# A change to a kernel

A Trainium2 kernel in raw Bass. Each change is traced through the code before it is run; then its result is given, and at the end why.

## The inputs

From the reference program:

~~~python
kernel_name = 'mk_recurrent_d1_jaxref_r4_19575c'
_drawn_inputs = setup_inputs
def setup_inputs(seed: int=0):
    np.random.seed(seed)
    _w = jnp.asarray
    def _L0_attn_setup():
        import jax, jax.numpy as jnp
        import numpy as np
        def soft_clamp(x, lo, hi, sharpness):
            c = (hi + lo) / 2.0
            r = (hi - lo) / 2.0
            xn = (x - c) / (r + 1e-08)
            return jnp.tanh(xn * sharpness) / sharpness * r + c
        key = jax.random.key(seed)
        ks = jax.random.split(key, 7)
        B, L, D, N = (2, 512, 256, 16)
        x = jax.random.normal(ks[0], (B, L, D), dtype=jnp.float32)
        Wdt = jax.random.normal(ks[1], (D, D), dtype=jnp.float32) * 0.02
        bdt = jnp.full((D,), -2.0, dtype=jnp.float32)
        WB = jax.random.normal(ks[2], (N, D), dtype=jnp.float32) * (1.0 / np.sqrt(D))
        WC = jax.random.normal(ks[3], (N, D), dtype=jnp.float32) * (1.0 / np.sqrt(D))
        A_log = jax.random.normal(ks[4], (D, N), dtype=jnp.float32) * 0.1
        Dp = jnp.full((D,), 0.1, dtype=jnp.float32)
        return {'x': x, 'Wdt': Wdt, 'bdt': bdt, 'WB': WB, 'WC': WC, 'A_log': A_log, 'Dp': Dp}
    _L0_attn_in = _L0_attn_setup()
    def _L0_ffn_setup():
        import jax, jax.numpy as jnp
        import numpy as np
        import math
        N_EXP = 8
        TOP_K = 2
        CAPACITY_FACTOR = 1.25
        def _capacity(num_tokens):
            cap = math.floor(TOP_K * CAPACITY_FACTOR * num_tokens / N_EXP)
            cap += cap % 2
            return int(cap)
        key = jax.random.key(seed)
        k1, k2, k3, k4 = jax.random.split(key, 4)
        B, C, d = (4, 256, 256)
        x = jax.random.normal(k1, (B, C, d), dtype=jnp.float32)
        w_g = jax.random.normal(k2, (d, N_EXP), dtype=jnp.float32) * 0.02
        c_fc = jax.random.normal(k3, (N_EXP, d, 4 * d), dtype=jnp.float32) * 0.02
        c_proj = jax.random.normal(k4, (N_EXP, 4 * d, d), dtype=jnp.float32) * 0.02
        return {'x': x, 'w_g': w_g, 'c_fc': c_fc, 'c_proj': c_proj}
    _L0_ffn_in = _L0_ffn_setup()
    _d = {'L0_attn_x': _L0_attn_in['x'], 'L0_attn_Wdt': _L0_attn_in['Wdt'], 'L0_attn_bdt': _L0_attn_in['bdt'], 'L0_attn_WB': _L0_attn_in['WB'], 'L0_attn_WC': _L0_attn_in['WC'], 'L0_attn_A_log': _L0_attn_in['A_log'], 'L0_attn_Dp': _L0_attn_in['Dp'], 'L0_ffn_w_g': _L0_ffn_in['w_g'], 'L0_ffn_c_fc': _L0_ffn_in['c_fc'], 'L0_ffn_c_proj': _L0_ffn_in['c_proj']}
    _x0 = _d['L0_attn_x']
    _d['L0_attn_x'] = jax.random.normal(jax.random.fold_in(jax.random.key(seed), 1), (4, 1024, 256), dtype=_x0.dtype)
    del _x0
    return _d
def setup_inputs(seed=0):
    import zlib
    import numpy as np
    out = dict(_drawn_inputs(seed))
    spreads = {'L0_attn_bdt': (-2.0, 0.6), 'L0_attn_Dp': (0.10000000149011612, 0.6)}
    factors = {'L0_attn_Wdt': 8.0, 'L0_attn_A_log': 8.0}
    for name, (base, spread) in spreads.items():
        noise = np.random.default_rng([zlib.crc32(name.encode()), seed]).standard_normal(out[name].shape)
        drawn = base * np.exp(spread * noise) if base else spread * noise
        out[name] = jnp.asarray(drawn.astype(out[name].dtype))
    for name, factor in factors.items():
        out[name] = (out[name] * factor).astype(out[name].dtype)
    return out
~~~

## The kernel

This version passes the check below. Parts that the changes do not touch are left out, as marked.

~~~python
from contextlib import ExitStack
import concourse.bass as bass
from concourse import mybir
NB, NT, D, NS = 4, 1024, 256, 16
NE, CAP, FF = 8, 1280, 1024
P = 128
DH = D // P
TOK = NB * NT
TILES = TOK // P
CH = NT // P
HALF = 64
NHALF = NT // HALF
BLK = 16
NBLK = NT // BLK
BPB = P // BLK
QUAD = 4
QPB = BLK // QUAD
RING = 2 * BLK
# ... lines 19 to 27 stand in the diff
DT_LO, DT_HI, SHARP = 0.001, 0.1, 0.5
DT_C, DT_R = (DT_HI + DT_LO) / 2, (DT_HI - DT_LO) / 2
# ... lines 30 to 36 stand in the diff
    ctx = ExitStack()
    with ctx:
        def sb(name, shape, dt=f32):
# ... lines 40 to 47 stand in the diff
        ident = sb("ident", [P, P])
        ones = sb("ones", [P, P])
        bsum = sb("bsum", [P, P])
        winmask = sb("winmask", [P, 8])
        zeros = sb("zeros", [P, 2 * D])
# ... lines 53 to 55 left out
        a16 = sb("a16", [P, DH * NS])
        be = sb("be", [P, NT, 2])
        ccol = sb("ccol", [P, BLK + NT])
# ... lines 59 to 66 stand in the diff
        def take(n):
            at[0] += n
            assert at[0] <= ARENA, at[0]
            return arena[:, at[0] - n:at[0]]
        SD = NB * DH * HALF
        tanhb = take(2 * P * HALF).rearrange("p (f s t) -> p f s t", f=2, t=HALF)
        stage = take(2 * 2 * SD).rearrange("p (f w s) -> p f w s", f=2, w=2)
        da = take(RING * P).rearrange("p (t d) -> p t d", d=P)
        ur = take(RING * P).rearrange("p (t d) -> p t d", d=P)
        hr = take(RING * P).rearrange("p (t d) -> p t d", d=P)
        win = take(BLK * NG * WIN).rearrange("p (t c g) -> p t c g", g=NG, c=WIN)
        xt = take(DH * TS).rearrange("p (k s) -> p k s", k=DH)
# ... lines 79 to 86 stand in the diff
        vv = take(P)
        junk = take(2 * P).rearrange("p (f d) -> p f d", f=2)
# ... lines 89 to 96 left out
        at2 = [0]
        def lay(n):
            at2[0] += n
            assert at2[0] <= ARENA, at2[0]
            return arena[:, at2[0] - n:at2[0]]
        xnat = lay(TILES * D).rearrange("p (b i d) -> p b i d", b=NB, i=CH)
        xnT = lay(CH * DH * NB * P).rearrange("p (i k b t) -> p i k b t", i=CH, k=DH, b=NB)
        spl = lay(CH * DH * NB * P).rearrange("p (i k m) -> p i k m", i=CH, k=DH)
# ... lines 105 to 111 stand in the diff
        wdt_sb = lay(DH * D).rearrange("p (k m) -> p k m", k=DH)
        wb_sb = lay(DH * 32).rearrange("p (k m) -> p k m", k=DH)
        wc_sb = lay(DH * 32).rearrange("p (k m) -> p k m", k=DH)
# ... lines 115 to 119 left out
        JT = TILES
# ... lines 121 to 130 left out
        keepm = lay(NE * 2 * JT).rearrange("p (e k j) -> p e k j", e=NE, k=2)
        lows = lay(P)
        top = lay(2 * JT).rearrange("p (k j) -> p k j", k=2)
# ... lines 134 to 145 stand in the diff
            assert at3[0] <= ARENA, at3[0]
            return arena[:, at3[0] - n:at3[0]]
        GR = 4
        xl = end(2 * GR * D).rearrange("p (f g d) -> p f g d", f=2, g=GR)
        yl = end(2 * GR * D).rearrange("p (f g d) -> p f g d", f=2, g=GR)
        g0 = end(2 * GR * D).rearrange("p (f g d) -> p f g d", f=2, g=GR)
        g1 = end(2 * GR * D).rearrange("p (f g d) -> p f g d", f=2, g=GR)
# ... lines 153 to 155 left out
        ps = [ctx.enter_context(nc.psum_tensor(f"ps{i}", [P, 512], f32)) for i in range(8)]
        ld_x = [sem(f"ld_x{k}") for k in range(CH)]
        ld_w = sem("ld_w")
        ld_v = sem("ld_v")
        memz = sem("memz")
        padz = sem("padz")
# ... lines 162 to 165 left out
        xn_ready = sem("xn_ready")
# ... lines 167 to 172 left out
        sp_ready = sem("sp_ready")
# ... lines 174 to 184 left out
        dxn_ready = sem("dxn_ready")
        dx_done = [sem(f"dx_done{k}") for k in range(2)]
        lg_ps = sem("lg_ps")
        rt_in = sem("rt_in")
# ... lines 189 to 191 left out
        gap_exp = sem("gap_exp")
        route_ready = sem("route_ready")
# ... lines 194 to 200 stand in the diff
        h_ready = sem("h_ready")
        q_ready = sem("q_ready")
# ... lines 203 to 206 left out
        ta_ps = sem("ta_ps")
# ... lines 208 to 211 left out
        tanh_done = sem("tanh_done")
        stage_in = sem("stage_in")
# ... lines 214 to 219 left out
        decay_ready = sem("decay_ready")
        y_out = sem("y_out")
        dx_in = sem("dx_in")
        xrow_in = sem("xrow_in")
        xt_tp = sem("xt_tp")
        xt_in = sem("xt_in")
        mm1_ps = sem("mm1_ps")
        gelu_done = sem("gelu_done")
# ... lines 228 to 233 stand in the diff
        fin_y = [sem(f"fin_y{k}") for k in range(2)]
        fin_g = [sem(f"fin_g{k}") for k in range(2)]
        f_half = sem("f_half")
        f_ready = sem("f_ready")
# ... lines 238 to 246 left out
        for i in range(TPE):
            work += [("up", i, j, 4) for j in range(FC // 2)] + [("turn", i, 0, 1)] + [("down", i, c, 8) for c in range(2)]
        total = sum(w[3] for w in work)
        by_quad, n = [[] for _ in range(P // QUAD)], 0
# ... lines 251 to 256 stand in the diff
            for i in range(CH):
                sp.dma_start(xnat[:, :, i, :], xn_tok[:, :, i, :]).then_inc(ld_x[i], 16)
            sp.dma_start(wdt_sb, wdtT.rearrange("(k p) m -> p k m", p=P)).then_inc(ld_w, 16)
            sp.dma_start(wb_sb, wb.rearrange("(k p) m -> p k m", p=P)).then_inc(ld_w, 16)
            sp.dma_start(wc_sb, wc.rearrange("(k p) m -> p k m", p=P)).then_inc(ld_w, 16)
            sp.dma_start(wg_sb, w_g.rearrange("(k p) m -> p k m", p=P)).then_inc(ld_w, 16)
# ... lines 263 to 274 stand in the diff
                sp.wait_ge(fst_ready, i + 1)
                for h in range(2):
                    sp.dma_start(feed[2 * i + h, :, 0, :].rearrange("p (g t) -> p g t", t=HALF),
                                 dtc[:, i % 2].rearrange("p (g h t) -> p h g t", h=2, t=HALF)[:, h]).then_inc(fst_done[i % 2], 16)
                sp.dma_start(feed[2 * i:2 * i + 2, :, 1, :].rearrange("h p s -> p h s"),
                             dxc[:, i % 2].rearrange("p (h s) -> p h s", h=2)).then_inc(fst_done[i % 2], 16)
            sp.dma_start(feed[NHALF, :, 0, :], dtc[:, 1, 0:SD]).then_inc(fst_done[0], 16)
            sp.dma_start(feed[NHALF, :, 1, :], dxc[:, 1, 0:SD]).then_inc(fst_done[0], 16)
            sp.wait_ge(fst_done[0], 48 * CH // 2 + 32)
            sp.wait_ge(fst_done[1], 48 * CH // 2)
# ... lines 285 to 317 stand in the diff
                        sp.wait_ge(tanh_done, m * 2 + f + 1)
# ... lines 319 to 329 stand in the diff
            sp.wait_ge(decay_ready, NHALF + 1)
            sp.wait_ge(ta_ps, NT // QUAD + 1)
            sp.wait_ge(y_out, 16 * (NBLK + 2) + 1)
            for i in range(CH):
                if i >= 2:
# ... lines 335 to 340 stand in the diff
            sp.wait_ge(o_ready, CH)
# ... lines 342 to 349 stand in the diff
            n = [0]
            def made(ins):
                n[0] += 1
                ins.then_inc(consts, 1)
            g.memset(zeros[:, :], 0.0).then_inc(memz, 1)
# ... lines 355 to 360 left out
            made(g.memset(dtbias[:, :], -DT_C * SHARP / (DT_R + 1e-8)))
            made(g.memset(lows, 1.0))
# ... lines 363 to 369 stand in the diff
            pk = pick[:, :, :].rearrange("p t (g n) -> p t g n", g=NG)
            made(g.affine_select(out=pk, in_=pk, compare_op=ALU.not_equal, fill=1.0, base=0,
                                 pattern=[[-NG, BLK], [-1, NG], [0, NS]], channel_multiplier=1))
            q4 = bsum[:, :].rearrange("p (b c) -> p b c", b=NB)
            made(g.affine_select(out=q4, in_=q4, compare_op=ALU.is_ge, fill=0.0, base=0,
                                 pattern=[[-32, NB], [0, 32]], channel_multiplier=1))
# ... lines 376 to 387 left out
            for i in range(CH + 3):
# ... lines 389 to 391 left out
                if i >= 3:
# ... lines 393 to 414 stand in the diff
                pool.wait_ge(m_ready, count)
                g.tensor_tensor(sv[:, slot, 1:2], mx, neghalf[:, 0:1], ALU.pow).then_inc(s_ready, 1)
            def windows(half, ccols, count, blk):
                pool.wait_ge(s_ready, count)
                g.tensor_tensor(cs, ccols, sv[:, half * BLK:(half + 1) * BLK, 1], ALU.mult).then_inc(cs_ready, 1)
                pool.wait_ge(cs_ready, blk)
# ... lines 421 to 445 stand in the diff
            links = [0]
# ... lines 447 to 488 left out
            v.tensor_scalar(a16[:, :], alog, -1.0 / 16.0, None, ALU.mult).then_inc(a_ready, 1)
            hops = [0]
            def hop(ins):
                hops[0] += 1
                ins.then_inc(rt_chain, 1)
# ... lines 494 to 500 stand in the diff
                hop(v.tensor_reduce(out=top[:, k, :], in_=cur.rearrange("p e j -> p j e"), axis=AX.X, op=ALU.max))
                hop(v.tensor_tensor(tmp, cur, top[:, k, :].unsqueeze(1).broadcast_to([P, NE, JT]), ALU.is_equal))
# ... lines 503 to 517 left out
            hop(v.tensor_tensor(inc, inc, tot, ALU.subtract))
            hop(v.tensor_tensor(inc, inc, ps[7][:, :].rearrange("p (e k j) -> p e k j", e=NE, k=2), ALU.add))
# ... lines 520 to 534 stand in the diff
                v.tensor_copy(dsb, ps[5][:, P:2 * P]).then_inc(e_chain, 1)
                dve.wait_ge(e_chain, i + 1)
                v.scalar_tensor_tensor(be[:, cols, 1], ps[5][:, 0:P], 1.0 / CLAMP ** 2, dsb, ALU.mult, ALU.mult).then_inc(e_used, 1)
            dve.wait_ge(bc_sb, CH)
            for i in range(CH):
# ... lines 540 to 547 left out
                v.tensor_tensor(dxc[:, i % 2].rearrange("p (t b k) -> p k b t", b=NB, k=DH),
                                dtc[:, i % 2].rearrange("p (k b t) -> p k b t", k=DH, b=NB), xnT[:, i], ALU.mult).then_inc(fst_ready, 1)
# ... lines 550 to 556 stand in the diff
            dve.wait_ge(loop_go, 5)
            for s_, c_ in ((T_ready, BLK), (v_ready, BLK), (ac_ready, BLK), (m_ready, BLK), (h_ready, BLK), (q_ready, BLK)):
                dve.sem_inc(s_, c_)
# ... lines 560 to 595 left out
            def last_product(i):
# ... lines 597 to 600 left out
                v.tensor_tensor(sl[:, f], sl[:, f], yl[:, f], ALU.mult).then_inc(f_mul, 1)
                dve.wait_ge(f_mul, i + 1)
                if i >= 2:
                    dve.wait_ge(o_out[f], 16 * (i // 2))
# ... lines 605 to 611 stand in the diff
                    v.tensor_scalar(fm[:, f, b, :], g0[:, f, b, :], wsel[:, 0, b * CH + i:b * CH + i + 1], None,
                                    ALU.mult).then_inc(f_half, 1)
                for b in range(NB):
                    dve.wait_ge(f_half, NB * i + b + 1)
                    v.scalar_tensor_tensor(fm[:, f, b, :], g1[:, f, b, :], wsel[:, 1, b * CH + i:b * CH + i + 1],
                                           fm[:, f, b, :], ALU.mult, ALU.add).then_inc(f_ready, 1)
# ... lines 618 to 621 left out
        def _(act):
# ... lines 623 to 629 left out
            act.wait_ge(consts, CONSTS)
            a.activation(alog, alog, ACT.Tanh, scale=0.1).then_inc(a_tanh, 1)
# ... lines 632 to 637 stand in the diff
                    last = a.activation(xnT[:, i, k].rearrange("p b t -> p (b t)"), ps[TURN_BANKS[i % 2][k]][:, :], ACT.Copy)
                last.then_inc(xt_sb, 1)
            turned(0)
            for i in range(CH):
# ... lines 642 to 646 left out
                for k in range(DH):
                    a.activation(rel[:, i % 2, k, :], ps[2 + k][:, :], ACT.Relu, bias=bdt_sb[:, k:k + 1])
                    last = a.activation(spl[:, i, k, :], ps[2 + k][:, :], ACT.Abs, bias=bdt_sb[:, k:k + 1])
                last.then_inc(z_used, 1)
                act.wait_ge(z_used, i + 1)
                link(a.activation(spl[:, i], spl[:, i], ACT.Exp, scale=-1.0))
                a.activation(spl[:, i], spl[:, i], ACT.Ln, bias=1.0).then_inc(sp_half, 1)
# ... lines 654 to 659 stand in the diff
                if i + 2 < CH:
                    soft_clamp(i + 2)
                if i == 0:
# ... lines 663 to 672 stand in the diff
            act.sem_inc(da_done, 2)
# ... lines 674 to 702 stand in the diff
                a.activation(ysb, ps[3][:, 0:P], ACT.Copy).then_inc(y_sb, 1)
            with act.Fori(0, CH) as m:
                for g in range(BPB):
# ... lines 706 to 709 left out
                    for q in range(QPB):
# ... lines 711 to 724 left out
                        for kind, i, j, _ in by_quad[g * QPB + q]:
                            if kind == "up":
                                if j == 0:
                                    act.wait_ge(mm2_ps, m * (TPE * 2) + (i * 2 + 1))
                                act.wait_ge(mm1_ps, m * (TPE * FC // 2) + (i * FC // 2 + j + 2))
                                a.activation(hid[:, 2 * j:2 * j + 2, :].rearrange("p c s -> p (c s)"), ps[4 + j % 2][:, :],
                                             ACT.Gelu).then_inc(gelu_done, 1)
                            elif kind == "turn":
                                act.wait_ge(xt_tp, m * TPE + (i + 2))
# ... lines 734 to 740 stand in the diff
                        if g % 4 == 0 and q == 0:
                            act.wait_ge(stage_in, m * 32 + (16 * (f + 2)))
                            act.wait_ge(ta_ps, m * (P // QUAD) + (f * (HALF // QUAD) + 1))
                        last = tanh_ops(1 - f, 2 * (QPB * (g % 4) + q), 2)
# ... lines 745 to 757 left out
        def _(pe):
# ... lines 759 to 770 left out
            for i in range(CH):
# ... lines 772 to 789 left out
                for b in range(NB):
                    j = b * CH + i
                    for k in range(DH):
                        last = t.matmul(ps[6][:, j * NE:(j + 1) * NE], xnT[:, i, k, b, :], wg_sb[:, k, :],
                                        start=k == 0, stop=k == DH - 1)
                if i == CH - 1:
                    last.then_inc(lg_ps, 1)
            pe.wait_ge(rt_in, 1)
# ... lines 798 to 803 stand in the diff
                    pe.wait_ge(e_used, i)
                for b in range(NB):
                    for k in range(DH):
                        t.matmul(ps[5][32 * b:32 * b + 32, 0:P], ones[:, 0:32], sq[:, k, b * P:(b + 1) * P],
# ... lines 808 to 813 stand in the diff
            pe.sem_inc(mm1_ps, 1)
            pe.sem_inc(mm2_ps, 1)
            pe.sem_inc(y_done, 1)
            pe.sem_inc(ta_ps, 1)
            def turn_rows(n):
                for k in range(DH):
# ... lines 820 to 832 stand in the diff
                pe.wait_ge(dx_in, (n + 1) * 16)
                t.matmul(ps[3][:, 0:P], ident[:, :], dxt, start=True, stop=False)
                for j in range(BLK):
                    last = t.matmul(ps[3][:, 0:P], win[:, j, BLK - 1 - j:2 * BLK - 1 - j, :].rearrange("p c g -> p (c g)"), hr[:, half * BLK + j, :],
# ... lines 837 to 839 left out
            with pe.Fori(0, CH) as m:
                for g in range(BPB):
# ... lines 842 to 845 left out
                    for q in range(QPB):
# ... lines 847 to 858 left out
                        for kind, i, j, _ in by_quad[g * QPB + q]:
                            if kind == "up":
# ... lines 861 to 864 left out
                                pe.wait_ge(gelu_done, m * (TPE * FC // 2) + (i * FC // 2 + j + 1))
                                for c in range(2):
                                    for k in range(DH):
                                        last = t.matmul(ps[4 + j % 2][:, c * TS:(c + 1) * TS],
                                                        wf[:, k, (2 * j + c) * P:(2 * j + c + 1) * P], xt[:, k, :],
# ... lines 870 to 876 stand in the diff
                                    if i == 0:
                                        pe.wait_ge(wp_in, m * 16 + 16)
                                    pe.wait_ge(gelu_done, m * (TPE * FC // 2) + ((i + 1) * FC // 2 + 2))
                                    pe.wait_ge(ye_sb, m * TPE + (i + 1))
                                for k in range(FC):
                                    last = t.matmul(ps[7][:, j * D:(j + 1) * D], hid[:, k, j * P:(j + 1) * P], wp[:, k, :],
# ... lines 883 to 923 left out
~~~

## The check

Each version is built for the chip and then run in the instruction-level simulator with its race detector on. The run must end, and the outputs must be finite and agree with the reference within bounds. A version can fail by a data race, a semaphore race, a deadlock, NaN or inf, wrong values, a read of memory that it has not written, or a refusal by the build. The simulator fills memory that was never written with NaN and refuses most reads of bytes that still belong to an earlier tile.

## Change 1, to the kernel above

~~~diff
--- before.py
+++ after.py
@@ -19,9 +19,8 @@
 SLOTS = NE * CAP
 TS = 256
 TPE = CAP // TS
-PADROWS = 2 * TS
-TRASH = SLOTS + PADROWS
-XE_ROWS = TRASH + 2 * TOK
+SC = SLOTS // P
+EC = CAP // P
 YPAD = 2 * BLK
 FC = FF // P
 CLAMP = 20.0
@@ -30,7 +29,7 @@
 WIN = 2 * BLK - 1
 NG = NB * DH
 TURN_BANKS = ((0, 1), (5, 7))
-CONSTS = 20
+CONSTS = 22
 def build(nc, x, wdtT, bdt, wb, wc, a_log, dpar, w_g, c_fc, c_proj, out):
     f32, bf16, i32 = mybir.dt.float32, mybir.dt.bfloat16, mybir.dt.int32
     ALU, ACT, AX = mybir.AluOpType, mybir.ActivationFunctionType, mybir.AxisListType
@@ -40,8 +39,8 @@
             return ctx.enter_context(nc.sbuf_tensor(name, shape, dt))
         def sem(name):
             return ctx.enter_context(nc.semaphore(name))
-        xe = nc.dram_tensor("xe", (XE_ROWS, D), f32, kind="Internal").ap()
-        ye = nc.dram_tensor("ye", (SLOTS, D), f32, kind="Internal").ap()
+        xnd = nc.dram_tensor("xnd", (TOK + P, D), f32, kind="Internal").ap()
+        moe = nc.dram_tensor("moe", (2 * TOK + P, D), f32, kind="Internal").ap()
         feed = nc.dram_tensor("feed", (NHALF + 1, P, 2, NB * DH * HALF), f32, kind="Internal").ap()
         dx = nc.dram_tensor("dx", (NT + YPAD, NB, D), f32, kind="Internal").ap()
         ys = nc.dram_tensor("ys", (NT + YPAD, NB, D), f32, kind="Internal").ap()
@@ -59,8 +58,10 @@
         mv = sb("mv", [P, TILES, 2])
         rstd = sb("rstd", [P, TILES])
         wsel = sb("wsel", [P, 2, TILES])
-        src_i = sb("src_i", [P, 2, TILES], i32)
-        dst_i = sb("dst_i", [P, 2, TILES], i32)
+        slot_src = sb("slot_src", [P, SC + EC], i32)
+        slot_dst = sb("slot_dst", [P, SC], i32)
+        src_now = sb("src_now", [P, EC], i32)
+        dst_now = sb("dst_now", [P, EC], i32)
         ARENA = 40704
         arena = sb("arena", [P, ARENA])
         at = [0]
@@ -79,8 +80,8 @@
         hid = take(FC * TS).rearrange("p (k s) -> p k s", k=FC)
         xrow = take(2 * D).rearrange("p (c d) -> p c d", c=2)
         yrow = take(2 * D).rearrange("p (c d) -> p c d", c=2)
-        wf = sb("wf", [P, DH, FF])
-        wp = sb("wp", [P, FC, D])
+        wf = sb("wf", [P, DH, FF])[:, :, :]
+        wp = sb("wp", [P, FC, D])[:, :, :]
         ysb = take(P)
         xin = take(P)
         dxt = take(P)
@@ -105,7 +106,7 @@
         rel = lay(2 * DH * NB * P).rearrange("p (f k m) -> p f k m", f=2, k=DH)
         dtc = lay(2 * 2 * SD).rearrange("p (f s) -> p f s", f=2)
         dxc = lay(2 * 2 * SD).rearrange("p (f s) -> p f s", f=2)
-        sq = lay(DH * NB * P).rearrange("p (k m) -> p k m", k=DH)
+        sq = rel[:, 0]
         sqb = lay(P)
         dsb = lay(P)
         dxn = lay(2 * NB * D).rearrange("p (f b d) -> p f b d", f=2, b=NB)
@@ -134,12 +135,25 @@
         eix = lay(2 * JT).rearrange("p (k j) -> p k j", k=2)
         rank = lay(2 * JT).rearrange("p (k j) -> p k j", k=2)
         keep = lay(2 * JT).rearrange("p (k j) -> p k j", k=2)
-        row = lay(2 * JT).rearrange("p (k j) -> p k j", k=2)
-        trash = lay(2 * JT).rearrange("p (k j) -> p k j", k=2)
-        trash_i = lay(2 * JT).bitcast(i32).rearrange("p (k j) -> p k j", k=2)
+        lo = lay(2 * JT).rearrange("p (k j) -> p k j", k=2)
+        hi = lay(2 * JT).rearrange("p (k j) -> p k j", k=2)
+        rank_i = lay(2 * JT).bitcast(i32).rearrange("p (k j) -> p k j", k=2)
+        lo_i = lay(2 * JT).bitcast(i32).rearrange("p (k j) -> p k j", k=2)
+        hi_i = lay(2 * JT).bitcast(i32).rearrange("p (k j) -> p k j", k=2)
+        rowid = lay(2 * JT).rearrange("p (k j) -> p k j", k=2)
+        rowid_i = lay(2 * JT).bitcast(i32).rearrange("p (k j) -> p k j", k=2)
+        cols_i = lay(P).bitcast(i32)
+        cols = lay(P)
+        pcol = lay(1)
+        acc = lay(SC)
+        free = lay(SC)
+        dt0 = lay(SD)
+        lohot = wp.rearrange("p k d -> p (k d)").rearrange("p (f n c) -> p f n c", f=2, n=8)
+        wflat = wf.rearrange("p k d -> p (k d)")
+        hihot = wflat[:, 0:8 * SC].rearrange("p (n c) -> p n c", n=8)
+        hirow = wflat[:, 8 * SC:24 * SC].rearrange("p (f n c) -> p f n c", f=2, n=8)
         pw = lay(4 * JT).rearrange("p (k j) -> p k j", k=4)
         alog = lay(DH * NS)
-        prologue_words = at2[0]
         at3 = [0]
         def end(n):
             at3[0] += n
@@ -194,7 +208,14 @@
         a_tanh = sem("a_tanh")
         a_exp = sem("a_exp")
         a_ready = sem("a_ready")
-        scat_done = sem("scat_done")
+        xn_out = sem("xn_out")
+        lo_ready = sem("lo_ready")
+        hi_half = sem("hi_half")
+        hi_ready = sem("hi_ready")
+        hot_used = sem("hot_used")
+        slots_ready = sem("slots_ready")
+        dt0_ready = sem("dt0_ready")
+        rows_staged = sem("rows_staged")
         loop_go = sem("loop_go")
         init_win = sem("init_win")
         T_ready = sem("T_ready")
@@ -228,6 +249,7 @@
         mm2_ps = sem("mm2_ps")
         ye_sb = sem("ye_sb")
         ye_out = sem("ye_out")
+        yrow_free = sem("yrow_free")
         wf_in = sem("wf_in")
         wp_in = sem("wp_in")
         fin_x = [sem(f"fin_x{k}") for k in range(2)]
@@ -251,6 +273,18 @@
         for w in work:
             by_quad[min(P // QUAD - 1, (n + w[3] // 2) * (P // QUAD) // total)].append(w)
             n += w[3]
+        at_step = {}
+        for qd, items in enumerate(by_quad):
+            for kind, i, j, _ in items:
+                if kind == "turn" or (kind == "down" and j == 1):
+                    for c in range(2):
+                        k = qd * QUAD - BLK + 2 * QUAD + (4 * c if kind == "down" else 0)
+                        while k in at_step:
+                            k += 1
+                        at_step[k] = (kind, i, c)
+        freed_at = {k + 4: i for k, (kind, i, c) in at_step.items() if kind == "down" and c == 1}
+        assert max(freed_at) < P and not set(freed_at) & set(at_step), (freed_at, at_step)
+        assert min(at_step) >= 0 and max(at_step) < P, at_step
         block = ctx.enter_context(nc.Block())
         @block.sync
         def _(sp):
@@ -263,12 +297,9 @@
             sp.dma_start(bdt_sb, bdt.rearrange("(k p) -> p k", p=P), allow_slow_non_contiguous=True).then_inc(ld_v, 16)
             sp.dma_start(alog.rearrange("p (k n) -> p k n", k=DH), a_log.rearrange("(k p) n -> p k n", p=P)).then_inc(ld_v, 16)
             sp.dma_start(dpb, dpar.rearrange("(a d) -> a d", a=1).broadcast_to([P, D])).then_inc(ld_v, 16)
-            sp.wait_ge(memz, 1)
-            sp.dma_start(xe[0:TRASH, :].rearrange("(r p) d -> p r d", p=P),
-                         zeros[:, 0:D].unsqueeze(1).broadcast_to([P, TRASH // P, D])).then_inc(padz, 16)
-            for b in range(NB):
-                sp.dma_start(dx[0:YPAD, b, :], zeros[0:YPAD, 0:D]).then_inc(padz, 16)
-            for i in range(CH):
+            for i in range(CH):
+                sp.wait_ge(xn_ready, i + 1)
+                sp.dma_start(xnd[0:TOK, :].rearrange("(b i p) d -> p b i d", p=P, i=CH)[:, :, i, :], xnat[:, :, i, :]).then_inc(xn_out, 16)
                 sp.wait_ge(dxn_ready, i + 1)
                 sp.dma_start(dx_tok[:, i], dxn[:, i % 2]).then_inc(dx_done[i % 2], 16)
             for i in range(CH):
@@ -285,33 +316,22 @@
             for k in range(2):
                 sp.wait_ge(dx_done[k], 16 * CH // 2)
             sp.sem_inc(loop_go, 1)
+            sp.wait_ge(padz, 16 * (NB + 3))
             sp.wait_ge(loop_go, 5)
             sp.sem_inc(y_out, 1)
-            sp.sem_inc(ye_out, 1)
             sp.dma_start(stage[:, 0, :, :], feed[0]).then_inc(stage_in, 16)
-            sp.dma_start(xrow, xe[0:TS, :].rearrange("(c p) d -> p c d", p=P)).then_inc(xrow_in, 16)
-            sp.wait_ge(xt_tp, 1)
-            sp.dma_start(xrow, xe[TS:2 * TS, :].rearrange("(c p) d -> p c d", p=P)).then_inc(xrow_in, 16)
+            sp.wait_ge(stage_in, 16)
             def load_dx(n, at):
                 sp.wait_ge(y_done, n + 1)
                 sp.dma_start(dxt, dx[at, :, :].rearrange("t b (k d) -> (t b k) d", k=DH)).then_inc(dx_in, 16)
             def store_y(n, at):
                 sp.wait_ge(y_sb, n + 1)
                 sp.dma_start(ys[at, :, :].rearrange("t b (k d) -> (t b k) d", k=DH), ysb).then_inc(y_out, 16)
-            def experts_rows(m, kind, i, j):
-                if kind == "turn":
-                    sp.wait_ge(xt_tp, m * TPE + i + 2)
-                    sp.dma_start(xrow, xe[bass.ds(m * CAP + (i + 2) * TS, TS), :]
-                                 .rearrange("(c p) d -> p c d", p=P)).then_inc(xrow_in, 16)
-                if kind == "down" and j == 1:
-                    sp.wait_ge(ye_sb, m * TPE + i + 2)
-                    sp.dma_start(ye[bass.ds(m * CAP + i * TS, TS), :]
-                                 .rearrange("(c p) d -> p c d", p=P), yrow).then_inc(ye_out, 16)
             with sp.Fori(0, CH) as m:
                 sp.wait_ge(mm1_ps, m * (TPE * FC // 2) + 1)
-                sp.dma_start(wf[:, :, :], c_fc[bass.ds(m, 1), :, :].rearrange("e (k p) f -> p (e k) f", p=P)).then_inc(wf_in, 16)
+                sp.dma_start(wf, c_fc[bass.ds(m, 1), :, :].rearrange("e (k p) f -> p (e k) f", p=P)).then_inc(wf_in, 16)
                 sp.wait_ge(mm2_ps, m * (TPE * 2) + 1)
-                sp.dma_start(wp[:, :, :], c_proj[bass.ds(m, 1), :, :].rearrange("e (k p) d -> p (e k) d", p=P)).then_inc(wp_in, 16)
+                sp.dma_start(wp, c_proj[bass.ds(m, 1), :, :].rearrange("e (k p) d -> p (e k) d", p=P)).then_inc(wp_in, 16)
                 for g in range(BPB):
                     if g % 4 == 0:
                         f = g // 4
@@ -319,11 +339,7 @@
                         sp.dma_start(stage[:, 1 - f, :, :].rearrange("p w s -> p (w s)"),
                                      feed[bass.ds(m * 2 + f + 1, 1), :, :, :].rearrange("h p w s -> p (h w s)")).then_inc(stage_in, 16)
                     load_dx(m * BPB + g, bass.ds(m * P + g * BLK, BLK))
-                    for kind, i, j, _ in sum(by_quad[g * QPB:g * QPB + 2], []):
-                        experts_rows(m, kind, i, j)
                     store_y(m * BPB + g, bass.ds(m * P + g * BLK, BLK))
-                    for kind, i, j, _ in sum(by_quad[g * QPB + 2:(g + 1) * QPB], []):
-                        experts_rows(m, kind, i, j)
             for n in range(NBLK, NBLK + 2):
                 load_dx(n, slice(n * BLK, (n + 1) * BLK))
                 store_y(n, slice(n * BLK, (n + 1) * BLK))
@@ -335,6 +351,11 @@
                     sp.wait_ge(o_ready, i - 1)
                 sp.dma_start(xl[:, i % 2], xn_tok[:, :, i, :]).then_inc(fin_x[i % 2], 16)
                 sp.dma_start(yl[:, i % 2], ys_tok[:, i]).then_inc(fin_y[i % 2], 16)
+                if i == 0:
+                    sp.wait_ge(ye_out, 32 * NE * TPE)
+                for k, to in enumerate((g0, g1)):
+                    sp.dma_start(to[:, i % 2], moe[k * TOK:(k + 1) * TOK, :].rearrange("(b i p) d -> p b i d", p=P, i=CH)[:, :, i, :])\
+                        .then_inc(fin_g[i % 2], 16)
                 if i >= 1:
                     sp.wait_ge(o_ready, i)
                     sp.dma_start(out_tok[:, :, i - 1, :], ol[:, (i - 1) % 2]).then_inc(o_out[(i - 1) % 2], 16)
@@ -342,8 +363,7 @@
             sp.dma_start(out_tok[:, :, CH - 1, :], ol[:, (CH - 1) % 2]).then_inc(o_out[(CH - 1) % 2], 16)
             for k in range(2):
                 sp.wait_ge(o_out[k], 16 * CH // 2)
-            sp.wait_ge(padz, 16 * (NB + 1))
-            sp.wait_ge(ye_out, 16 * NE * TPE + 1)
+            sp.wait_ge(xn_out, 16 * CH)
         @block.gpsimd
         def _(pool):
             g = nc.gpsimd
@@ -363,7 +383,9 @@
             made(g.memset(keepm, 1.0))
             made(g.memset(ccol[:, 0:BLK], 0.0))
             made(g.iota(iom_i, pattern=[[1, NE], [0, JT]], base=-NE, channel_multiplier=0))
-            made(g.iota(trash_i, pattern=[[TOK, 2], [P, JT]], base=TRASH, channel_multiplier=1))
+            made(g.iota(rowid_i, pattern=[[TOK, 2], [P, JT]], base=-2 * TOK, channel_multiplier=1))
+            made(g.iota(cols_i, pattern=[[1, P]], base=0, channel_multiplier=0))
+            made(g.memset(slot_src[:, SC:], 0))
             pool.wait_ge(consts, n[0])
             made(g.affine_select(out=ident[:, :], in_=ident[:, :], compare_op=ALU.not_equal, fill=1.0, base=0,
                                  pattern=[[-1, P]], channel_multiplier=1))
@@ -393,22 +415,34 @@
                     c = i - 3
                     pool.wait_ge(sp_half, c + 1)
                     g.tensor_tensor(spl[:, c], spl[:, c], rel[:, c % 2], ALU.add).then_inc(sp_ready, 1)
-            pool.wait_ge(padz, 16 * (NB + 1))
-            pool.wait_ge(route_ready, 1)
-            pool.wait_ge(xn_ready, CH)
-            for b in range(NB):
-                for i in range(CH):
-                    for k in range(2):
-                        g.indirect_dma_start(
-                            out=xe, out_offset=bass.IndirectOffsetOnAxis(ap=dst_i[:, k, b * CH + i:b * CH + i + 1], axis=0),
-                            in_=xnat[:, b, i, :], in_offset=None,
-                            bounds_check=XE_ROWS - 1, oob_is_err=True).then_inc(scat_done, 16)
-            pool.wait_ge(scat_done, 16 * 2 * TILES)
+            for n in range(CH):
+                pool.wait_ge(hi_half, n + 1)
+                if n >= 2:
+                    pool.wait_ge(hot_used, n - 1)
+                g.tensor_tensor(hirow[:, n % 2], hihot,
+                                rowid.rearrange("p k j -> p (k j)")[:, 8 * n:8 * (n + 1)].unsqueeze(2).broadcast_to([P, 8, SC]),
+                                ALU.mult).then_inc(hi_ready, 1)
             pool.sem_inc(loop_go, 1)
             pool.wait_ge(loop_go, 5)
             g.memset(win, 0.0).then_inc(init_win, 1)
             g.memset(sv, 1.0).then_inc(init_win, 1)
             pool.wait_ge(init_win, 2)
+            def gather(c, rows):
+                g.indirect_dma_start(out=xrow[:, c, :], out_offset=None, in_=xnd,
+                                     in_offset=bass.IndirectOffsetOnAxis(ap=rows, axis=0),
+                                     bounds_check=TOK + P - 1, oob_is_err=True).then_inc(xrow_in, 16)
+            def scatter(c, rows):
+                g.indirect_dma_start(out=moe, out_offset=bass.IndirectOffsetOnAxis(ap=rows, axis=0),
+                                     in_=yrow[:, c, :], in_offset=None,
+                                     bounds_check=2 * TOK + P - 1, oob_is_err=True).then_inc(ye_out, 16)
+            pool.wait_ge(slots_ready, 1)
+            pool.wait_ge(xn_out, 16 * CH)
+            pool.wait_ge(padz, 16 * (NB + 3))
+            gather(0, slot_src[:, 0:1])
+            gather(1, slot_src[:, 1:2])
+            pool.wait_ge(xt_tp, 1)
+            gather(0, slot_src[:, 2:3])
+            gather(1, slot_src[:, 3:4])
             pool.sem_inc(win_ready, 1)
             pool.sem_inc(s_ready, BLK)
             def scale_of(slot, count):
@@ -421,25 +455,36 @@
                 pool.wait_ge(y_done, blk + 1)
                 g.tensor_tensor(win[:, :, BLK - 1, :], cs.unsqueeze(2).broadcast_to([P, BLK, NG]),
                                 winmask[:, :].unsqueeze(1).broadcast_to([P, BLK, NG]), ALU.mult).then_inc(win_ready, 1)
-            with pool.Fori(0, NT // RING) as r:
-                for k in range(RING):
-                    scale_of((k - 1) % RING, r * RING + (k + 1 + BLK))
+            with pool.Fori(0, CH) as m:
+                for k in range(P):
+                    if k in at_step:
+                        kind, i, c = at_step[k]
+                        if kind == "turn" and c == 0:
+                            pool.wait_ge(xt_tp, m * TPE + (i + 2))
+                        elif kind == "down" and c == 0:
+                            pool.wait_ge(ye_sb, m * TPE + (i + 2))
+                        elif kind == "down":
+                            pool.wait_ge(ye_out, m * (32 * TPE) + (32 * i + 16))
+                    if k in freed_at:
+                        pool.wait_ge(ye_out, m * (32 * TPE) + 32 * (freed_at[k] + 1))
+                    scale_of((k - 1) % RING, m * P + (k + 1 + BLK))
                     if k % BLK == 0:
-                        windows(1 - k // BLK, ccol[:, bass.ds(r * RING + k, BLK)], r * RING + (k + 1 + BLK), r * 2 + (k // BLK + 1))
+                        windows(1 - k // BLK % 2, ccol[:, bass.ds(m * P + k, BLK)], m * P + (k + 1 + BLK), m * BPB + (k // BLK + 1))
+                    if k == 1:
+                        pool.wait_ge(xrow_in, m * (32 * TPE) + 64)
+                        g.tensor_copy(src_now[:, :], slot_src[:, bass.ds(m * EC + 4, EC)]).then_inc(rows_staged, 1)
+                        g.tensor_copy(dst_now[:, :], slot_dst[:, bass.ds(m * EC, EC)]).then_inc(rows_staged, 1)
+                        pool.wait_ge(rows_staged, m * 2 + 2)
+                    if k in freed_at:
+                        pool.sem_inc(yrow_free, 1)
+                    if k in at_step:
+                        kind, i, c = at_step[k]
+                        if kind == "turn":
+                            gather(c, src_now[:, 2 * i + c:2 * i + c + 1])
+                        else:
+                            scatter(c, dst_now[:, 2 * i + c:2 * i + c + 1])
             scale_of(RING - 1, NT + 1 + BLK)
             windows(1, ccol[:, NT:NT + BLK], NT + 1 + BLK, NBLK + 1)
-            pool.wait_ge(ye_out, 16 * NE * TPE + 1)
-            pool.wait_ge(decay_ready, NHALF + 1)
-            pool.wait_ge(ta_ps, NT // QUAD + 1)
-            for i in range(CH):
-                if i >= 2:
-                    pool.wait_ge(f_ready, NB * (i - 1))
-                for b in range(NB):
-                    for k, to in enumerate((g0, g1)):
-                        g.indirect_dma_start(
-                            out=to[:, i % 2, b, :], out_offset=None, in_=ye,
-                            in_offset=bass.IndirectOffsetOnAxis(ap=src_i[:, k, b * CH + i:b * CH + i + 1], axis=0),
-                            bounds_check=SLOTS - 1, oob_is_err=True).then_inc(fin_g[i % 2], 16)
         @block.vector
         def _(dve):
             v = nc.vector
@@ -494,7 +539,9 @@
                 dve.wait_ge(rt_chain, hops[0])
             dve.wait_ge(lg_ps, 1)
             hop(v.tensor_copy(iom, iom_i))
-            hop(v.tensor_copy(trash, trash_i))
+            hop(v.tensor_copy(rowid, rowid_i))
+            hop(v.tensor_copy(cols, cols_i))
+            hop(v.tensor_scalar(pcol, rowid[:, 0, 0:1], float(2 * TOK), None, ALU.add))
             hop(v.tensor_copy(lg, ps[6][:, 0:NE * JT].rearrange("p (j e) -> p e j", e=NE)))
             for k in range(2):
                 cur = lg if k == 0 else lgw
@@ -520,15 +567,29 @@
             hop(v.tensor_tensor(inc, inc, ohf, ALU.mult))
             hop(v.tensor_reduce(out=rank, in_=inc.rearrange("p e k j -> p k j e"), axis=AX.X, op=ALU.add))
             hop(v.tensor_scalar(keep, rank, float(CAP), None, ALU.is_lt))
-            hop(v.tensor_scalar(row, eix, float(NE), float(CAP), ALU.add, ALU.mult))
-            hop(v.tensor_tensor(row, row, rank, ALU.add))
-            hop(v.tensor_tensor(rank, row, keep, ALU.mult))
-            hop(v.tensor_copy(src_i[:, :, :], rank))
-            hop(v.tensor_tensor(row, row, trash, ALU.subtract))
-            hop(v.tensor_tensor(row, row, keep, ALU.mult))
-            hop(v.tensor_tensor(row, row, trash, ALU.add))
-            v.tensor_copy(dst_i[:, :, :], row)
+            hop(v.tensor_copy(rank_i, rank))
+            v.tensor_scalar(lo_i, rank_i, P - 1, None, ALU.bitwise_and)
+            hop(v.tensor_scalar(hi_i, rank_i, P.bit_length() - 1, None, ALU.logical_shift_right))
+            v.tensor_copy(lo, lo_i)
+            v.tensor_copy(hi, hi_i)
+            hop(v.tensor_scalar(eix, eix, float(NE), float(EC), ALU.add, ALU.mult))
+            hop(v.scalar_tensor_tensor(hi, hi, 1.0, eix, ALU.add, ALU.add))
+            hop(v.tensor_tensor(hi, hi, keep, ALU.mult))
+            v.tensor_scalar(hi, hi, -1.0, None, ALU.add).then_inc(rt_in, 1)
             v.tensor_tensor(wsel[:, :, :], pw[:, 2:4, :], keep, ALU.mult).then_inc(route_ready, 1)
+            def one_hot(n):
+                def each(a, c):
+                    return a.rearrange("p k j -> p (k j)")[:, 8 * n:8 * (n + 1)].unsqueeze(2).broadcast_to([P, 8, c])
+                if n >= 2:
+                    dve.wait_ge(hot_used, n - 1)
+                v.tensor_tensor(lohot[:, n % 2], cols.unsqueeze(1).broadcast_to([P, 8, P]), each(lo, P), ALU.is_equal)\
+                    .then_inc(lo_ready, 1)
+                if n >= 1:
+                    dve.wait_ge(hi_ready, n)
+                else:
+                    dve.wait_ge(rt_in, 2)
+                v.tensor_tensor(hihot, cols[:, 0:SC].unsqueeze(1).broadcast_to([P, 8, SC]), each(hi, SC), ALU.is_equal)\
+                    .then_inc(hi_half, 1)
             def norm_of_input(i):
                 cols = slice(i * P, (i + 1) * P)
                 dve.wait_ge(e_ps, i + 1)
@@ -550,7 +611,20 @@
                 if i >= 1:
                     norm_of_input(i - 1)
                 v.tensor_tensor(sqb, be[:, i * P:(i + 1) * P, 0], be[:, i * P:(i + 1) * P, 0], ALU.mult).then_inc(sqb_ready, 1)
+                one_hot(i)
+                if i == 0:
+                    v.tensor_scalar(dt0.rearrange("p (g t) -> p g t", t=HALF),
+                                    spl[:, 0].rearrange("p k (b h t) -> p h (k b) t", b=NB, h=2)[:, 0],
+                                    DT_R / SHARP, DT_C, ALU.mult, ALU.add).then_inc(dt0_ready, 1)
             norm_of_input(CH - 1)
+            dve.wait_ge(hot_used, CH)
+            hop(v.tensor_scalar(acc, ps[7][:, 0:SC], float(2 * TOK), None, ALU.add))
+            hop(v.tensor_scalar(free, acc, float(2 * TOK), pcol, ALU.is_equal, ALU.mult))
+            hop(v.tensor_tensor(acc, acc, free, ALU.add))
+            v.tensor_copy(slot_dst[:, :], acc)
+            hop(v.tensor_scalar(free, acc, float(TOK), -float(TOK), ALU.is_ge, ALU.mult))
+            hop(v.tensor_tensor(free, free, acc, ALU.add))
+            v.tensor_copy(slot_src[:, 0:SC], free).then_inc(slots_ready, 1)
             dve.wait_ge(e_used, CH)
             dve.wait_ge(route_ready, 1)
             dve.sem_inc(loop_go, 1)
@@ -605,7 +679,7 @@
                 v.tensor_tensor(ol[:, f], sl[:, f], xl[:, f], ALU.add).then_inc(o_ready, 1)
             for i in range(CH):
                 f = i % 2
-                dve.wait_ge(fin_g[f], 16 * 2 * NB * (i // 2 + 1))
+                dve.wait_ge(fin_g[f], 32 * (i // 2 + 1))
                 if i >= 2:
                     dve.wait_ge(silu_done, i - 1)
                 for b in range(NB):
@@ -632,6 +706,14 @@
             act.wait_ge(a_tanh, 1)
             a.activation(alog, alog, ACT.Exp, scale=10.0).then_inc(a_exp, 1)
             a.preload_act_table_set("natural_log_exp_and_others")
+            act.wait_ge(memz, 1)
+            act.wait_ge(ld_x[CH - 1], 16)
+            for k in range(2):
+                act.dma_start(moe[k * TOK:(k + 1) * TOK, :].rearrange("(r p) d -> p r d", p=P),
+                              zeros[:, 0:D].unsqueeze(1).broadcast_to([P, TILES, D])).then_inc(padz, 16)
+            act.dma_start(xnd[TOK:TOK + P, :], zeros[:, 0:D]).then_inc(padz, 16)
+            for b in range(NB):
+                act.dma_start(dx[0:YPAD, b, :], zeros[0:YPAD, 0:D]).then_inc(padz, 16)
             def turned(i):
                 act.wait_ge(xt_ps, i + 1)
                 for k in range(DH):
@@ -654,6 +736,13 @@
             def soft_clamp(i):
                 act.wait_ge(sp_ready, i + 1)
                 a.activation(spl[:, i], spl[:, i], ACT.Tanh, bias=dtbias[:, :], scale=SHARP / (DT_R + 1e-8)).then_inc(th_ready, 1)
+            def tanh_ops(f, first, count, dt_=None):
+                src = (stage[:, f, 0, :] if dt_ is None else dt_).rearrange("p (k b t) -> p b k t", b=NB, k=DH)
+                dst = tanhb[:, f, :, :].rearrange("p (b k n) t -> p b k n t", b=NB, k=DH)
+                for c in range(first, first + count):
+                    k, n_ = divmod(c, NS)
+                    last = a.activation(dst[:, :, k, n_, :], src[:, :, k, :], ACT.Tanh, scale=a16[:, c:c + 1])
+                return last
             soft_clamp(0)
             soft_clamp(1)
             for i in range(CH):
@@ -663,10 +752,19 @@
                     act.wait_ge(gap_ready, 1)
                     a.activation(pw[:, 3, :], pw[:, 0, :], ACT.Exp).then_inc(gap_exp, 1)
                 act.wait_ge(fst_ready, i + 1)
+                if i == 0:
+                    act.wait_ge(sp_ready, CH)
                 if i >= 1:
                     act.wait_ge(e_ps, i)
                 a.activation(sq.rearrange("p k (b t) -> p k b t", b=NB), dxc[:, i % 2].rearrange("p (t b k) -> p k b t", b=NB, k=DH),
                              ACT.Square).then_inc(sq_ready, 1)
+                if i == 0:
+                    act.wait_ge(xn_out, 16 * CH)
+                    act.wait_ge(dxn_ready, CH)
+                    act.wait_ge(a_ready, 1)
+                    act.wait_ge(dt0_ready, 1)
+                last = tanh_ops(0, 4 * i, 4, dt0)
+            last.then_inc(tanh_done, 1)
             act.wait_ge(sq_ready, CH)
             act.sem_inc(loop_go, 1)
             act.wait_ge(loop_go, 5)
@@ -674,29 +772,20 @@
             act.sem_inc(u_done, 1)
             act.sem_inc(gelu_done, 2)
             act.sem_inc(ye_sb, 1)
-            def tanh_ops(f, first, count):
-                src = stage[:, f, 0, :].rearrange("p (k b t) -> p b k t", b=NB, k=DH)
-                dst = tanhb[:, f, :, :].rearrange("p (b k n) t -> p b k n t", b=NB, k=DH)
-                for c in range(first, first + count):
-                    k, n_ = divmod(c, NS)
-                    last = a.activation(dst[:, :, k, n_, :], src[:, :, k, :], ACT.Tanh, scale=a16[:, c:c + 1])
-                return last
+            act.sem_inc(yrow_free, 1)
             def decay_ops(f):
                 for c in range(4):
                     flat = tanhb[:, f, c * 32:(c + 1) * 32, :].rearrange("p s t -> p (s t)")
                     last = a.activation(flat, flat, ACT.Exp, scale=16.0)
                 return last
-            act.wait_ge(a_ready, 1)
-            act.wait_ge(stage_in, 16)
-            tanh_ops(0, 0, DH * NS).then_inc(tanh_done, 1)
             act.wait_ge(tanh_done, 1)
             decay_ops(0).then_inc(decay_ready, 1)
-            act.wait_ge(xt_tp, 1)
-            a.activation(xt.rearrange("p k s -> p (k s)"), ps[6][:, :], ACT.Copy).then_inc(xt_in, 1)
             def inputs_out_of_psum(n):
                 act.wait_ge(x_ps, n + 1)
                 a.activation(xin, ps[3][:, P:2 * P], ACT.Copy).then_inc(x_sb, 1)
             inputs_out_of_psum(0)
+            act.wait_ge(xt_tp, 1)
+            a.activation(xt.rearrange("p k s -> p (k s)"), ps[6][:, :], ACT.Copy).then_inc(xt_in, 1)
             def y_out_of_psum(n):
                 act.wait_ge(y_done, n + 2)
                 act.wait_ge(y_out, n * 16 + 1)
@@ -734,7 +823,7 @@
                                 a.activation(xt.rearrange("p k s -> p (k s)"), ps[6][:, :], ACT.Copy).then_inc(xt_in, 1)
                             elif j == 1:
                                 act.wait_ge(mm2_ps, m * (TPE * 2) + (i * 2 + 3))
-                                act.wait_ge(ye_out, m * (16 * TPE) + (i * 16 + 1))
+                                act.wait_ge(yrow_free, m * TPE + (i + 1))
                                 a.activation(yrow.rearrange("p c d -> p (c d)"), ps[7][:, :], ACT.Copy).then_inc(ye_sb, 1)
                         if q == QPB - 1:
                             inputs_out_of_psum(m * BPB + (g + 1))
@@ -798,6 +887,13 @@
             flat = ohb.rearrange("p e k j -> p (e k j)")
             t.matmul(ps[7][:, :], lows, flat, start=True, stop=True)
             t.matmul(ps[6][:, :], ones[:, :], flat, start=True, stop=True).then_inc(rank_ps, 1)
+            def slots(n):
+                pe.wait_ge(lo_ready, n + 1)
+                pe.wait_ge(hi_ready, n + 1)
+                for c in range(8):
+                    last = t.matmul(ps[7][:, 0:SC], lohot[:, n % 2, c, :], hirow[:, n % 2, c, :],
+                                    start=n == 0 and c == 0, stop=n == CH - 1 and c == 7)
+                last.then_inc(hot_used, 1)
             for i in range(CH):
                 pe.wait_ge(sq_ready, i + 1)
                 if i >= 1:
@@ -808,6 +904,7 @@
                                  start=k == 0, stop=k == DH - 1)
                 pe.wait_ge(sqb_ready, i + 1)
                 t.matmul(ps[5][:, P:2 * P], bsum[:, :], sqb, start=True, stop=True).then_inc(e_ps, 1)
+                slots(i)
             pe.wait_ge(e_ps, CH)
             pe.sem_inc(loop_go, 1)
             pe.wait_ge(loop_go, 5)
@@ -820,13 +917,13 @@
                     for c in range(2):
                         last = t.transpose(ps[6][:, k * TS + c * P:k * TS + (c + 1) * P], xrow[:, c, k * P:(k + 1) * P], ident[:, :])
                 return last
-            pe.wait_ge(xrow_in, 16)
-            turn_rows(0).then_inc(xt_tp, 1)
             def turn_inputs(f, block_):
                 c = block_ * P
                 return t.transpose(ps[3][:, P:2 * P], stage[:, f, 1, c:c + P], ident[:, :])
             pe.wait_ge(stage_in, 16)
             turn_inputs(0, 0).then_inc(x_ps, 1)
+            pe.wait_ge(xrow_in, 32)
+            turn_rows(0).then_inc(xt_tp, 1)
             def output(n, count, half):
                 pe.wait_ge(win_ready, n + 1)
                 pe.wait_ge(h_ready, count)
@@ -870,7 +967,7 @@
                                                         start=k == 0, stop=k == DH - 1)
                                 last.then_inc(mm1_ps, 1)
                             elif kind == "turn":
-                                pe.wait_ge(xrow_in, m * (16 * TPE) + 16 * (i + 2))
+                                pe.wait_ge(xrow_in, m * (32 * TPE) + 32 * (i + 2))
                                 turn_rows(i + 1).then_inc(xt_tp, 1)
                             else:
                                 if j == 0:
~~~

### Trace

1. Hunks in diff order.
- Constants: `SC` = 80, `EC` = 10; `CONSTS` 20 to 22.
- DRAM: `xe`, `ye` become `xnd` (4096+128 rows) and `moe` (8192+128 rows).
- SBUF: `slot_src` [128,90], `slot_dst` [128,80], `src_now`, `dst_now`. `sq` aliases `rel[:, 0]`; `lohot` lies in `wp`; `hihot`, `hirow` lie in `wf`; new arena pieces include `acc`, `free`, `dt0`.
- `at_step` and `freed_at` schedule row movement on the Pool loop.
- sync: stores `xnd`, loses zero fills and expert rows, reads `moe` at the end.
- gpsimd: the scatter goes; `hirow` products, gathers, scatters and an 8-trip loop arrive.
- vector: slot arithmetic, one-hots, `dt0`. scalar: zero DMAs, early tanh from `dt0`, `yrow_free`. tensor: `slots(n)` into `ps[7]`, `turn_rows(0)` moved.

2. Do the constants add up? `trash_i` goes; `rowid_i`, `cols_i` and the `slot_src` memset come: 20-1+3 = 22. `padz` gets 2+1+4 = 7 DMAs from the scalar queue, matching `16 * (NB + 3)`.

3. Arena size. Removed are `sq` 1024 and three pieces of 64. Added are seven of 64, 128+128+1, 80+80 and 512 = 1377 words. Net growth is 161 words. The previous total needs lines 115-119 and 121-130, which are left out, so the assert cannot be summed. `lohot` fills 2048 of `wp`'s 2048 words; `hihot` and `hirow` end at 1920 of `wf`'s 2048.

4. Slot values. Token t, choice k has `rowid` = t + 4096k - 8192, never zero. `lo` = rank & 127 and `hi` = e*10 + (rank>>7), or -1 when dropped. Each filled slot receives one product, so `acc` = t + 4096k. An empty slot gives 8192, plus `pcol` = p, which is 8192+p, inside `moe` and unique within one scatter. The source subtracts 4096 when at least 4096: t for either choice, 4096+p for an empty slot, which is a zeroed `xnd` row. Both layouts use `(b i p)`, agreeing with the iota's j*128+p. The values hold.

5. One-hot buffers. At n=0 `lohot` is written, `rt_in` 2 is awaited, then `hihot`. Pool multiplies after `hi_half` 1; PE reads after `lo_ready` 1 and `hi_ready` 1. At n=2 both writers wait `hot_used` 1, which is n=0 consumed. At n=7 they wait 6. `hihot` is rewritten only after `hi_ready` n. The sixty-four matmuls into `ps[7]` have one `start`, at n=0, c=0; the intervening matmuls use `ps[5]`. The Trainium skill's PSUM page makes `first_mm` clear only its own bank, so the sum survives. Vector reads `ps[7]` after `hot_used` 8. The weights' DMAs wait `mm1_ps` and `mm2_ps`, which PE raises only after `loop_go` 5.

6. `sq` over `rel[:, 0]`: can Pool still be reading `rel`? `act.wait_ge(sp_ready, CH)` precedes the first Square, and all eight adds increment that semaphore. Closed.

7. Early tanh writes `tanhb[:, 0]`, arena words 0 to 8191, exactly `xnat`. Its late readers include the `xnd` stores and the producer of `dxn`. Scalar waits `xn_out` 128 and `dxn_ready` 8, plus `a_ready` and `dt0_ready`. Is there a cycle? Vector produces `dt0` after `one_hot(0)`, whose wait is on routing; the scalar work for that, `gap_exp`, is issued earlier in the same trip. None is found. `dt0`'s order is (k b) t, the same as the `dtc` to `feed` copy.

8. The at_step arithmetic: 33 units per i, 165 in total. Turns fall in quads 3, 9, 15, 22, 28, so k = 4/5, 28/29, 52/53, 80/81, 104/105. Last downs fall in quads 5, 12, 18, 24, 31, so k = 12/16, 40/44, 64/68, 88/92, 116/120. `freed_at` is 20, 48, 72, 96, 124. There are no collisions and the asserts hold.

9. Gather counts. The prologue gives 64 in `xrow_in` and each m adds 160. PE at m=0, i=0 waits 64; at m=7, i=4 it waits 1120+192 = 1312, and the last gathers reach 1344. Turn 0 refills `xrow` after `xt_tp` 2, which is `turn_rows(1)`. `src_now` is rewritten at k=1 after m*160+64, meaning every gather using it has landed. At m=7 the copy spans columns 74 to 83 of 90, and the padding is memset to 0.

10. Scatter counts. m=0, i=0: c=0 waits `ye_sb` 2; c=1 waits `ye_out` 16; release waits 32. The end is 1280, which sync awaits before reading `moe`. No two scatters overlap, so repeated trash rows do not race. `yrow_free` preset 1 meets i=0; i=1 at quad 12 needs the release at k=20.

11. Could Pool's waits lock the recurrence? At k = 4qd-8 Pool waits on work in quad qd. Ring reuse of 32 steps asks only for steps at or below about 4qd-13 even with a 16-step lead, already issued by Pool. `output(g)` needs the window made at k = 16(g-1), also earlier. The exact PE and ACT waits in 842-858 and 706-724 are left out; the printed counts leave room.

12. Startup order: PE does `turn_inputs`, then waits `xrow_in` 32; Pool issues those gathers before waiting `xt_tp` 1; scalar drains `x_ps` first. This is consistent.

13. Is the arena handover complete? Scalar raises `loop_go` after `sq_ready` 8, but the final four tanh reads of `dt0` come after that Square, and only `tanh_done` marks them. Likewise vector raises `loop_go` after the copy that reads `free`, without waiting `slots_ready`. The PSUM page says a sequencer increment does not signal completion of engine work. A fault needs an early writer on those words: `stage` 16384-18431, `win` 30720-34687, `xrow` 37248-37759 and `dxt` 38528-38655 appear to lie below them. `sv` lies in left-out lines, past 39040. `dt0` and `free` lie near the prologue's end, at about 39000 or more. Overlap with `sv` cannot be decided. The `win` memset runs before `sv`'s, which leaves time.

14. The tail: `g0` is refilled after `o_ready` i-1, which follows the products reading it. `fin_g` gets 32 per trip and is awaited as 32*(i//2+1). Two trips never share an unfinished parity, since o_ready spaces them.

15. Forecast: a pass. The riskiest access that closes is tanh over `xnat`, closed by `act.wait_ge(xn_out, 16 * CH)` and `act.wait_ge(dxn_ready, CH)`. The residual risk is step 13, a data race if `sv` shares words with `free` or `dt0`; after that come the unsummed arena and a lock in unseen waits.

Verdict before the run: it passes the check (chance of passing: 64 in 100).

### Result

The version passed the check.

## Why change 1 passed

A near version failed with a semaphore race:

~~~text
SemaphoreRace: PE (I-3833) waits for semaphore $172 stage_in >= 16, which can be met by SP (I-141) (incremented it to 16) and also by SP (I-172) (incremented it to 32): on hardware the wait may pass after either.
~~~

From that version to this one (the hunks that bear on the fault; 8 others are left out):

~~~diff
--- before.py
+++ after.py
@@ -318,4 +321,5 @@
             sp.sem_inc(y_out, 1)
             sp.dma_start(stage[:, 0, :, :], feed[0]).then_inc(stage_in, 16)
+            sp.wait_ge(stage_in, 16)
             def load_dx(n, at):
                 sp.wait_ge(y_done, n + 1)
~~~

The easiest place to break was `stage_in`, which counts every load into `stage`: one before the loop and two in each trip of it. In the passing kernel before the change, the scalar engine ran `act.wait_ge(stage_in, 16)` ahead of the first tanh. `tanh_done` 1 therefore implied that the `feed[0]` load had landed, and `sp.wait_ge(tanh_done, m * 2 + f + 1)` held back the second load.

The change takes the first tanh from `dt0`, so `tanh_done` 1 no longer says anything about `stage`. The waits on `mm1_ps` and `mm2_ps` for 1 are met by PE's preset increments, so neither orders the two loads.

The added `sp.wait_ge(stage_in, 16)` right after the first load restores the order. Nothing later on the sync queue is issued until the count is full. The near version lacks that line. Its message says PE's wait for `stage_in >= 16` can be met by I-141 (to 16) and also by I-172 (to 32); these are the first load and the loop's first load, since only the sync queue's loads into `stage` raise this semaphore.

The rule behind the message: an increment that a `>=` wait does not count, and that can meet it in place of one that it counts, must be ordered after that wait or after the increments that it counts. The Trainium skill's DMA page gives the chip side: two DMAs in flight on one semaphore can mix their partial counts, so a wait may pass before the earlier data has landed. The near version on a chip: not run.

The trace in hindsight. The forecast was right, but the deciding line was never examined: step 12 follows PE through `turn_inputs` and calls the start "consistent" without asking which load meets `stage_in` 16. Steps 2 to 5 and 8 to 10 recount correctly (22 constants, 161 words net, 33 units per `i`, 1312 and 1344, 1280). Step 13's "at about 39000 or more" for `dt0` and `free` is a guess on left-out lines, and "leaves time" is no ordering. Step 11's ring-reuse bound rests partly on left-out lines as well. The pass settles for the simulator that the arena fits, that nothing locks and that no race on `sv` was reported; it settles nothing about the chip.

To carry over. When a change gives the first consumer of a DMA another source, check whether that consumer's wait was what kept a second DMA on the same semaphore from being issued before the first had landed.
